# A change to a kernel

A Trainium2 kernel in Tile for eight cores. Each change is traced through the code before it is run; then its result is given, and at the end why.

## The inputs

From the reference program:

~~~python
kernel_name = 'mk_sandwich_d1_jaxref_r8_d74506'
~~~

The reference program's inputs, by name, type and shape, before any split over the cores:

~~~text
L0_attn_x: bfloat16 [16, 256, 128]
L0_attn_w_qkv: bfloat16 [384, 128]
L0_attn_b_qkv: bfloat16 [384]
L0_attn_w_o: bfloat16 [128, 128]
L0_attn_b_o: bfloat16 [128]
L0_ffn_Wqkv: bfloat16 [384, 128]
L0_ffn_bqkv: bfloat16 [384]
L0_ffn_Wo: bfloat16 [128, 128]
L0_ffn_bo: bfloat16 [128]
L0_ffn_g1: bfloat16 [128]
L0_ffn_be1: bfloat16 [128]
L0_ffn_g2: bfloat16 [128]
L0_ffn_be2: bfloat16 [128]
L0_ffn_Wg: bfloat16 [8, 128]
L0_ffn_W1: bfloat16 [8, 128, 512]
L0_ffn_b1: bfloat16 [8, 512]
L0_ffn_W2: bfloat16 [8, 512, 128]
L0_ffn_b2: bfloat16 [8, 128]
~~~

## The kernel

This version passes the check below.

~~~python
import ml_dtypes
import numpy as np
import concourse.bass as bass
import concourse.tile as tile
from concourse import mybir
from concourse.kernels.custom_comms.mesh import tile_mesh_allgather_device, tile_mesh_alltoall_device
F32 = mybir.dt.float32
BF16 = mybir.dt.bfloat16
F16 = mybir.dt.float16
ALU = mybir.AluOpType
AF = mybir.ActivationFunctionType
AX = mybir.AxisListType
EPS = 1e-5
GROUPS = [list(range(8))]
CAP = 64
def input_shard_spec():
    return {"L0_attn_x": (("core_a", "core_b", "hbm"), None, None)}
def _consts():
    p = np.arange(128)
    eye = np.eye(128)
    pos = p % 8
    bf = np.zeros((128, 7, 128), np.float32)
    bf[:, 0] = eye
    bf[:, 1] = eye - 1.0 / 128
    bf[:, 2] = p[:, None] < p[None, :]
    bf[:, 3] = 1.0
    for r in range(8):
        bf[r, 4] = pos == r
        bf[r, 5] = -30000.0 * (pos != r)
    blk = np.zeros((128, 8, 64), np.float32)
    for r in range(8):
        blk[r, r] = 1.0
    bf = np.concatenate([bf.reshape(128, -1), blk.reshape(128, -1)], 1)
    f32 = np.zeros((128, 128 + 4 + 4 + 16 + 16), np.float32)
    f32[:, 0:128] = eye - 1.0 / 128
    for k in range(4):
        f32[:, 128 + k] = (p % 32) // 8 == k
        f32[:, 132 + k] = p + 128 * k
    f32[:, 136:152] = np.tile(float(CAP) * np.arange(8), 2)[None, :]
    f32[:, 152:168] = np.tile(8.0 - np.arange(8), 2)[None, :]
    h = np.zeros((128, 512 + 256), np.float16)
    h[:, :512] = np.arange(512)[None, :]
    h[:, 512:640] = eye
    h[:, 640:768] = 1.0
    return bf.astype(ml_dtypes.bfloat16), f32, h
def kernel(tc: tile.TileContext, ins: dict, outs: list) -> None:
    nc = tc.nc
    out = outs[0]
    x = ins["L0_attn_x"]
    cb_np, cf_np, ch_np = _consts()
    cb_d = nc.inline_tensor(cb_np, name="cb")
    cf_d = nc.inline_tensor(cf_np, name="cf")
    ch_d = nc.inline_tensor(ch_np, name="ch")
    V, A, G, T = nc.vector, nc.scalar, nc.gpsimd, nc.tensor
    with (
        tc.tile_pool(name="const", bufs=1) as cp,
        tc.tile_pool(name="work", bufs=1) as wk,
        tc.tile_pool(name="rot", bufs=3) as rot,
        tc.tile_pool(name="psb", bufs=2, space=bass.MemoryType.PSUM) as psb,
        tc.tile_pool(name="psa", bufs=4, space=bass.MemoryType.PSUM) as psa,
    ):
        def acc(dt=F32, n=512):
            return psa.tile([128, n], dt, name="acc", tag="acc")
        def wt(shape, dt, name):
            return wk.tile(shape, dt, name=name)
        x0 = wt([128, 4, 128], BF16, "x0")
        for S in range(8):
            (nc.sync if S % 2 == 0 else nc.scalar).dma_start(
                out=x0[16 * S : 16 * S + 16, :, :].rearrange("p b d -> p (b d)"),
                in_=x[:, 32 * S : 32 * S + 32, :].rearrange("s (a b) d -> s a (b d)", b=4),
            )
        cb = cp.tile([128, cb_np.shape[1]], BF16, name="cb")
        G.dma_start(out=cb[:], in_=cb_d[:, :])
        ident, cen, tri, ones_b, mskl, mskr = (cb[:, 128 * k : 128 * k + 128] for k in range(6))
        blk = cb[:, 896 : 896 + 512]
        wq1 = cp.tile([128, 3, 128], BF16, name="wq1")
        G.dma_start(out=wq1[:], in_=ins["L0_attn_w_qkv"][:, :].rearrange("(t p) d -> p t d", p=128))
        brow = cp.tile([12, 128], BF16, name="brow")
        G.dma_start(out=brow[0:3, :], in_=ins["L0_attn_b_qkv"][:].rearrange("(t p) -> t p", p=128))
        cf = cp.tile([128, cf_np.shape[1]], F32, name="cf")
        G.dma_start(out=cf[:], in_=cf_d[:, :])
        wo1 = cp.tile([128, 128], BF16, name="wo1")
        nc.sync.dma_start(out=wo1[:], in_=ins["L0_attn_w_o"][:, :])
        G.dma_start(out=brow[3:6, :], in_=ins["L0_ffn_bqkv"][:].rearrange("(t p) -> t p", p=128))
        for k, nm in enumerate(("L0_attn_b_o", "L0_ffn_bo", "L0_ffn_g1", "L0_ffn_be1")):
            nc.sync.dma_start(out=brow[6 + k : 7 + k, :], in_=ins[nm][:].unsqueeze(0))
        wq2 = cp.tile([128, 3, 128], BF16, name="wq2")
        nc.sync.dma_start(out=wq2[:], in_=ins["L0_ffn_Wqkv"][:, :].rearrange("(t p) d -> p t d", p=128))
        wo2 = cp.tile([128, 128], BF16, name="wo2")
        nc.sync.dma_start(out=wo2[:], in_=ins["L0_ffn_Wo"][:, :])
        wg = cp.tile([8, 128], BF16, name="wg")
        nc.sync.dma_start(out=wg[:], in_=ins["L0_ffn_Wg"][:, :])
        gb = cp.tile([128, 4, 128], BF16, name="gb")
        for k, nm in enumerate(("L0_ffn_g1", "L0_ffn_be1", "L0_ffn_g2", "L0_ffn_be2")):
            nc.sync.dma_start(out=gb[:, k, :], in_=ins[nm][:].partition_broadcast(128))
        ch = cp.tile([128, ch_np.shape[1]], F16, name="ch")
        nc.sync.dma_start(out=ch[:], in_=ch_d[:, :])
        iota, ident16, ones16 = ch[:, 0:512], ch[:, 512:640], ch[:, 640:768]
        b1p = cp.tile([128, 4, 128], BF16, name="b1p")
        G.memset(b1p[:], 0.0)
        nc.sync.dma_start(out=b1p[0:8, :, :], in_=ins["L0_ffn_b1"][:, :].rearrange("(k e) (c f) -> (e c) k f", e=2, c=4))
        b2b = cp.tile([128, 4, 128], BF16, name="b2b")
        b2v = ins["L0_ffn_b2"][:, :].rearrange("(k e) d -> e k d", e=2)
        for e in range(2):
            nc.sync.dma_start(out=b2b[64 * e : 64 * e + 64, :, :], in_=b2v[e].partition_broadcast(64))
        w1 = cp.tile([128, 8, 512], BF16, name="w1")
        nc.sync.dma_start(out=w1[:], in_=ins["L0_ffn_W1"][:, :, :].rearrange("e d f -> d e f"))
        w2 = cp.tile([128, 32, 128], BF16, name="w2")
        nc.sync.dma_start(out=w2[:], in_=ins["L0_ffn_W2"][:, :, :].rearrange("e (c p) d -> p (e c) d", p=128))
        epsc = cp.tile([128, 1], F32, name="epsc")
        V.memset(epsc[:], EPS)
        def stats(src, n, name):
            st = wt([128, n, 6], F32, name + "_st")
            mv = wt([128, n, 2], F32, name + "_mv")
            ln = wt([128, n], F32, name + "_ln")
            rs = wt([128, n], F32, name + "_rs")
            for b in range(n):
                V.bn_stats(out=st[:, b, :], in_=src[:, b, :])
            for b in range(n):
                V.bn_aggr(out=mv[:, b, :], in_=st[:, b, :])
            A.activation(out=ln[:], in_=mv[:, :, 1], func=AF.Ln, bias=epsc[:])
            A.activation(out=rs[:], in_=ln[:], func=AF.Exp, scale=-0.5)
            return mv, rs
        def norm(eng, dst, src, mv, rs, b):
            eng.tensor_scalar(
                out=dst, in0=src, scalar1=mv[:, b, 0:1], scalar2=rs[:, b : b + 1], op0=ALU.subtract, op1=ALU.mult
            )
        a32 = wt([128, 4, 128], F32, "a32")
        a16 = wt([128, 4, 128], BF16, "a16")
        alo = wt([128, 4, 128], BF16, "alo")
        mv, rs = stats(x0, 4, "ln0")
        for b in range(4):
            norm(V, a16[:, b, :], x0[:, b, :], mv, rs, b)
        pt = acc(BF16, 1024)
        for b in range(4):
            T.transpose(pt[:, 128 * b : 128 * b + 128], a16[:, b, :], ident)
        aT = wt([128, 2, 4, 64], BF16, "aT")
        for s in range(2):
            (V.tensor_copy if s == 0 else A.copy)(
                out=aT[:, s].rearrange("p b (S a) -> p b S a", a=8),
                in_=pt[:, 0:512].rearrange("p (b S s a) -> p s b S a", b=4, S=8, s=2)[:, s],
            )
        aT = aT[:].rearrange("p s b t -> p (s b t)")
        def transpose_w(w, name):
            pt = acc(BF16, 1024)
            for t in range(3):
                T.transpose(pt[:, 128 * t : 128 * t + 128], w[:, t, :], ident)
            o = cp.tile([128, 3, 128], BF16, name=name)
            V.tensor_copy(out=o[:].rearrange("p t e -> p (t e)"), in_=pt[:, 0:384])
            return o
        wq1T = transpose_w(wq1, "wq1T")
        pb = acc(BF16, 1024)
        T.transpose(pb[:, 0:3], brow[0:3, :], ident[0:3, 0:3])
        bc1 = cp.tile([128, 3], F32, name="bc1")
        V.tensor_copy(out=bc1[:], in_=pb[:, 0:3])
        kT = wt([128, 512], BF16, "kT")
        qb = wt([128, 512], BF16, "qb")
        q4 = wt([128, 4, 512], BF16, "q4")
        vA = wt([128, 4, 16, 9], BF16, "vA")
        G.memset(vA[:, :, :, 8:9], 1.0)
        for s in range(2):
            cs = slice(256 * s, 256 * s + 256)
            pq = acc()
            T.matmul(pq[:, 0:256], lhsT=wq1T[:, 0, :], rhs=aT[:, cs], start=True, stop=True)
            pk = acc()
            T.matmul(pk[:, 0:256], lhsT=wq1T[:, 1, :], rhs=aT[:, cs], start=True, stop=True)
            V.tensor_scalar(out=qb[:, cs], in0=pq[:, 0:256], scalar1=bc1[:, 0:1], scalar2=None, op0=ALU.add)
            A.activation(out=kT[:, cs], in_=pk[:, 0:256], func=AF.Identity, bias=bc1[:, 1:2])
            for k in range(4):
                V.tensor_scalar(out=q4[:, k, cs], in0=qb[:, cs], scalar1=cf[:, 128 + k : 129 + k], scalar2=None, op0=ALU.mult)
            pv = acc()
            for m in range(2):
                t = 2 * s + m
                T.matmul(pv[:, 128 * m : 128 * m + 128], lhsT=aT[:, 128 * t : 128 * t + 128], rhs=wq1T[:, 2, :], start=True, stop=True)
            V.tensor_copy(out=vA[:, 2 * s : 2 * s + 2, :, 0:8], in_=pv[:, 0:256].rearrange("p (t h c) -> p t h c", t=2, h=16))
        pb = acc(BF16, 1024)
        T.transpose(pb[:, 0:12], brow[:], ident[0:12, 0:12])
        bc = cp.tile([128, 12], F32, name="bc")
        V.tensor_copy(out=bc[:, 0:10], in_=pb[:, 0:10])
        bcb = cp.tile([128, 12], BF16, name="bcb")
        V.tensor_copy(out=bcb[:, 0:10], in_=pb[:, 0:10])
        pw = acc()
        T.matmul(pw[:, 0:128], lhsT=wo1[:], rhs=cen, start=True, stop=True)
        wo1T = cp.tile([128, 128], BF16, name="wo1T")
        V.tensor_copy(out=wo1T[:], in_=pw[:, 0:128])
        bo1p = cp.tile([128, 128], BF16, name="bo1p")
        G.memset(bo1p[:], 0.0)
        pw = acc()
        T.matmul(pw[0:1, 0:128], lhsT=bcb[:, 2:3], rhs=wo1T[:], start=True, stop=False)
        T.matmul(pw[0:1, 0:128], lhsT=bcb[:, 6:7], rhs=cen, start=False, stop=True)
        V.tensor_copy(out=bo1p[0:1, :], in_=pw[0:1, 0:128])
        for b in range(4):
            norm(G, a32[:, b, :], x0[:, b, :], mv, rs, b)
            G.tensor_tensor(out=alo[:, b, :], in0=a32[:, b, :], in1=a16[:, b, :], op=ALU.subtract)
        SC1 = float(1.0 / np.sqrt(np.float32(128)))
        SC2 = float(1.0 / np.sqrt(32.0))
        def attention1(g):
            hT = wt([128, 2, 128], BF16, "hT%d" % g)
            pr = psa.tile([128, 512], F32, name="pr", tag="acc")
            prv = pr[:, 0:256].rearrange("p (b d) -> p b d", b=2)
            for s in range(2):
                po = acc()
                pov = po[:, 0:144].rearrange("p (h c) -> p h c", h=16)
                for ip in range(2):
                    ex = []
                    for m in range(2):
                        sc = psb.tile([128, 1024], F32, name="sc", tag="big")
                        for i2 in range(2):
                            i = 2 * ip + i2
                            T.matmul(
                                sc[:, 512 * i2 : 512 * i2 + 512].rearrange("p (j l) -> p j l", j=4),
                                lhsT=kT[32 * i : 32 * i + 32, 256 * s + 128 * m : 256 * s + 128 * m + 128],
                                rhs=q4[32 * i : 32 * i + 32, :, 256 * s + 128 * g : 256 * s + 128 * g + 128],
                                start=True, stop=True, tile_position=(32 * i, 0),
                            )
                        e = rot.tile([128, 8, 128], BF16, name="ex", tag="ex%d" % m)
                        A.activation(out=e[:].rearrange("p j l -> p (j l)"), in_=sc[:], func=AF.Exp, scale=SC1)
                        ex.append(e)
                    for ij in range(8):
                        for m in range(2):
                            T.matmul(
                                pov[:, 8 * ip + ij, :], lhsT=ex[m][:, ij, :], rhs=vA[:, 2 * s + m, 8 * ip + ij, :],
                                start=(m == 0), stop=(m == 1),
                            )
                rc = wt([128, 16], F32, "rc%d%d" % (g, s))
                V.reciprocal(out=rc[:], in_=pov[:, :, 8])
                hd = rot.tile([128, 128], BF16, name="hd", tag="hd")
                V.tensor_tensor(
                    out=hd[:].rearrange("p (h c) -> p h c", h=16), in0=pov[:, :, 0:8],
                    in1=rc[:].unsqueeze(2).to_broadcast([128, 16, 8]), op=ALU.mult,
                )
                pt = acc(BF16, 1024)
                T.transpose(pt[:, 0:128], hd[:], ident)
                V.tensor_copy(
                    out=hT[:].rearrange("p b (S s a) -> p s b S a", S=8, s=2)[:, s],
                    in_=pt[:, 0:128].rearrange("p (b S a) -> p b S a", b=2, S=8),
                )
            for b in range(2):
                T.matmul(prv[:, b, :], lhsT=ident, rhs=a16[:, 2 * g + b, :], start=True, stop=False)
                T.matmul(prv[:, b, :], lhsT=ident, rhs=alo[:, 2 * g + b, :], start=False, stop=False)
                T.matmul(prv[:, b, :], lhsT=ones_b, rhs=bo1p[:], start=False, stop=False)
                T.matmul(prv[:, b, :], lhsT=hT[:, b, :], rhs=wo1T[:], start=False, stop=True)
            mv, rs = stats(prv, 2, "ln1%d" % g)
            x1s = wt([128, 2, 128], F32, "x1s%d" % g)
            for b in range(2):
                V.scalar_tensor_tensor(
                    out=x1s[:, b, :], in0=prv[:, b, :], scalar=rs[:, b : b + 1], in1=x0[:, 2 * g + b, :], op0=ALU.mult, op1=ALU.add
                )
            return x1s
        def exchange(g, x1s):
            x1 = wt([128, 2, 128], F32, "x1%d" % g)
            tile_mesh_alltoall_device(
                tc, x1[:].rearrange("p b d -> p (b d)"), x1s[:].rearrange("p b d -> p (b d)"),
                pattern="R (S p) f -> S (R p) f", sizes={"S": 8, "R": 8, "p": 16}, replica_groups=GROUPS,
            )
            return x1
        x1s0 = attention1(0)
        x1_0 = exchange(0, x1s0)
        wq2T = transpose_w(wq2, "wq2T")
        pb = acc(BF16, 1024)
        T.transpose(pb[:, 0:128], wo2[:], ident)
        T.transpose(pb[:, 128:136], wg[:], ident[0:8, 0:8])
        wo2T = cp.tile([128, 128], BF16, name="wo2T")
        V.tensor_copy(out=wo2T[:], in_=pb[:, 0:128])
        wgT = cp.tile([128, 8], BF16, name="wgT")
        V.tensor_copy(out=wgT[:], in_=pb[:, 128:136])
        bo2p = cp.tile([128, 128], BF16, name="bo2p")
        G.memset(bo2p[:], 0.0)
        pw = acc()
        T.matmul(pw[0:1, 0:128], lhsT=bcb[:, 5:6], rhs=wo2T[:], start=True, stop=False)
        T.matmul(pw[0:1, 0:128], lhsT=bcb[:, 7:8], rhs=ident, start=False, stop=True)
        V.tensor_copy(out=bo2p[0:1, :], in_=pw[0:1, 0:128])
        wgp = cp.tile([128, 8], F32, name="wgp")
        V.tensor_scalar(out=wgp[:], in0=wgT[:], scalar1=bc[:, 8:9], scalar2=None, op0=ALU.mult)
        pw = acc()
        T.matmul(pw[:, 0:8], lhsT=cf[:, 0:128], rhs=wgp[:], start=True, stop=True)
        def split(src, name):
            hi = cp.tile([128, 8], BF16, name=name + "h")
            lo = cp.tile([128, 8], BF16, name=name + "l")
            V.tensor_copy(out=hi[:], in_=src)
            V.tensor_tensor(out=lo[:], in0=src, in1=hi[:], op=ALU.subtract)
            return hi, lo
        gch, gcl = split(pw[:, 0:8], "gc")
        pw = acc()
        T.matmul(pw[:, 0:8], lhsT=wo2[:], rhs=gch[:], start=True, stop=False)
        T.matmul(pw[:, 0:8], lhsT=wo2[:], rhs=gcl[:], start=False, stop=True)
        goh, gol = split(pw[:, 0:8], "go")
        colb = cp.tile([128, 2, 128], BF16, name="colb")
        pw = acc()
        T.matmul(pw[:, 0:1], lhsT=wo2T[:], rhs=bcb[:, 5:6], start=True, stop=True)
        bo2c = cp.tile([128, 1], F32, name="bo2c")
        V.tensor_tensor(out=bo2c[:], in0=pw[:, 0:1], in1=bc[:, 7:8], op=ALU.add)
        V.tensor_copy(out=colb[:, 0, :], in_=bo2c[:].to_broadcast([128, 128]))
        V.tensor_copy(out=colb[:, 1, :], in_=bc[:, 9:10].to_broadcast([128, 128]))
        pw = acc()
        T.matmul(pw[:, 0:8], lhsT=colb[:, 1, :], rhs=wgT[:], start=True, stop=True)
        lc = cp.tile([128, 2, 8], F32, name="lc")
        V.tensor_copy(out=lc[:], in_=pw[:, 0:8].unsqueeze(1).to_broadcast([128, 2, 8]))
        g1b, be1b, g2b, be2b = (gb[:, k, :] for k in range(4))
        q2s, v2s = [], []
        for g in range(2):
            q2 = wt([128, 4, 256], BF16, "q2%d" % g)
            G.memset(q2[:], 0.0)
            v2 = wt([128, 2, 4, 33], BF16, "v2%d" % g)
            G.memset(v2[:, :, :, 32:33], 1.0)
            q2s.append(q2)
            v2s.append(v2)
        def layer2(g, x1):
            N = lambda nm: "%s%d" % (nm, g)
            ev = V.tensor_copy if g == 0 else A.copy
            mv, rs = stats(x1, 2, N("ln2"))
            c16 = wt([128, 2, 128], BF16, N("c16"))
            c32 = wt([128, 2, 128], F32, N("c32"))
            clo = wt([128, 2, 128], BF16, N("clo"))
            for b in range(2):
                norm(V, c16[:, b, :], x1[:, b, :], mv, rs, b)
            for b in range(2):
                norm(G, c32[:, b, :], x1[:, b, :], mv, rs, b)
                G.tensor_tensor(out=clo[:, b, :], in0=c32[:, b, :], in1=c16[:, b, :], op=ALU.subtract)
            pt = acc(BF16, 1024)
            for b in range(2):
                T.transpose(pt[:, 128 * b : 128 * b + 128], c16[:, b, :], ident)
            cT = wt([128, 256], BF16, N("cT"))
            ev(out=cT[:], in_=pt[:, 0:256])
            pq = acc()
            T.matmul(pq[:, 0:256], lhsT=wq2T[:, 0, :], rhs=cT[:], start=True, stop=True)
            pk = acc()
            T.matmul(pk[:, 0:256], lhsT=wq2T[:, 1, :], rhs=cT[:], start=True, stop=True)
            q2, v2 = q2s[g], v2s[g]
            for h in range(4):
                ps = slice(32 * h, 32 * h + 32)
                if g == 1 and h % 2:
                    A.activation(out=q2[ps, h, :], in_=pq[ps, 0:256], func=AF.Identity, bias=bc[ps, 3:4])
                else:
                    V.tensor_scalar(out=q2[ps, h, :], in0=pq[ps, 0:256], scalar1=bc[ps, 3:4], scalar2=None, op0=ALU.add)
            k2 = wt([128, 256], BF16, N("k2"))
            A.activation(out=k2[:], in_=pk[:, 0:256], func=AF.Identity, bias=bc[:, 4:5])
            pv = acc()
            for b in range(2):
                T.matmul(pv[:, 128 * b : 128 * b + 128], lhsT=cT[:, 128 * b : 128 * b + 128], rhs=wq2T[:, 2, :], start=True, stop=True)
            V.tensor_copy(out=v2[:, :, :, 0:32], in_=pv[:, 0:256].rearrange("p (t h c) -> p t h c", t=2, h=4))
            po = acc()
            pov = po[:, 0:264].rearrange("p (b h c) -> p b h c", b=2, h=4)
            h2 = wt([128, 2, 128], BF16, N("h2"))
            for b in range(2):
                sc = acc()
                scv = sc[:].rearrange("p (h q) -> p h q", h=4)
                T.matmul(scv, lhsT=mskl, rhs=mskr.unsqueeze(1).to_broadcast([128, 4, 128]), start=True, stop=False)
                T.matmul(scv, lhsT=k2[:, 128 * b : 128 * b + 128], rhs=q2[:, :, 128 * b : 128 * b + 128], start=False, stop=True)
                e = rot.tile([128, 4, 128], BF16, name="e2", tag="e2")
                A.activation(out=e[:].rearrange("p h q -> p (h q)"), in_=sc[:], func=AF.Exp, scale=SC2)
                for h in range(4):
                    T.matmul(pov[:, b, h, :], lhsT=e[:, h, :], rhs=v2[:, b, h, :], start=True, stop=True)
                rc = rot.tile([128, 4], F32, name="rc2", tag="rc2")
                V.reciprocal(out=rc[:], in_=pov[:, b, :, 32])
                V.tensor_tensor(
                    out=h2[:, b, :].rearrange("p (h c) -> p h c", h=4), in0=pov[:, b, :, 0:32],
                    in1=rc[:].unsqueeze(2).to_broadcast([128, 4, 32]), op=ALU.mult,
                )
            pt = acc(BF16, 1024)
            for b in range(2):
                T.transpose(pt[:, 128 * b : 128 * b + 128], clo[:, b, :], ident)
            cTl = wt([128, 256], BF16, N("cTl"))
            ev(out=cTl[:], in_=pt[:, 0:256])
            pr = acc()
            prv = pr[:, 0:256].rearrange("p (b d) -> p b d", b=2)
            pg = acc()
            pgv = pg[:, 0:16].rearrange("p (b e) -> p b e", b=2)
            h2T = wt([128, 2, 128], BF16, N("h2T"))
            pt = acc(BF16, 1024)
            for b in range(2):
                T.transpose(pt[:, 128 * b : 128 * b + 128], h2[:, b, :], ident)
            ev(out=h2T[:].rearrange("p b d -> p (b d)"), in_=pt[:, 0:256])
            for b in range(2):
                bs = slice(128 * b, 128 * b + 128)
                T.matmul(pgv[:, b, :], lhsT=cT[:, bs], rhs=gch[:], start=True, stop=False)
                T.matmul(pgv[:, b, :], lhsT=cT[:, bs], rhs=gcl[:], start=False, stop=False)
                T.matmul(pgv[:, b, :], lhsT=cTl[:, bs], rhs=gch[:], start=False, stop=False)
                T.matmul(pgv[:, b, :], lhsT=colb[:, 0, :], rhs=gch[:], start=False, stop=False)
                T.matmul(pgv[:, b, :], lhsT=h2T[:, b, :], rhs=goh[:], start=False, stop=False)
                T.matmul(pgv[:, b, :], lhsT=h2T[:, b, :], rhs=gol[:], start=False, stop=True)
            for b in range(2):
                T.matmul(prv[:, b, :], lhsT=ident, rhs=c16[:, b, :], start=True, stop=False)
                T.matmul(prv[:, b, :], lhsT=ident, rhs=clo[:, b, :], start=False, stop=False)
                T.matmul(prv[:, b, :], lhsT=ones_b, rhs=bo2p[:], start=False, stop=False)
                T.matmul(prv[:, b, :], lhsT=h2T[:, b, :], rhs=wo2T[:], start=False, stop=True)
            mv, rs = stats(prv, 2, N("ln3"))
            u = wt([128, 2, 128], F32, N("u"))
            y16 = wt([128, 2, 128], BF16, N("y16"))
            y32 = wt([128, 2, 128], F32, N("y32"))
            for b in range(2):
                V.scalar_tensor_tensor(out=u[:, b, :], in0=prv[:, b, :], scalar=mv[:, b, 0:1], in1=g1b, op0=ALU.subtract, op1=ALU.mult)
            lg = wt([128, 2, 8], F32, N("lg"))
            mx = wt([128, 2], F32, N("mx"))
            oh = wt([128, 2, 8], BF16, N("oh"))
            sl = wt([128, 2, 8], F32, N("sl"))
            slot = wt([128, 2], F32, N("slot"))
            rank8 = cf[:, 152:168].rearrange("p (b e) -> p b e", b=2)
            bc8 = lambda t: t[:].unsqueeze(2).to_broadcast([128, 2, 8])
            V.tensor_tensor(out=lg[:], in0=pgv, in1=bc8(rs), op=ALU.mult)
            V.tensor_tensor(out=lg[:], in0=lg[:], in1=lc[:], op=ALU.add)
            V.tensor_reduce(out=mx[:], in_=lg[:], axis=AX.X, op=ALU.max)
            V.tensor_tensor(out=lg[:], in0=lg[:], in1=bc8(mx), op=ALU.is_ge)
            V.tensor_tensor(out=lg[:], in0=lg[:], in1=rank8, op=ALU.mult)
            V.tensor_reduce(out=mx[:], in_=lg[:], axis=AX.X, op=ALU.max)
            V.tensor_tensor(out=oh[:], in0=rank8, in1=bc8(mx), op=ALU.is_equal)
            for b in range(2):
                V.scalar_tensor_tensor(out=y16[:, b, :], in0=u[:, b, :], scalar=rs[:, b : b + 1], in1=be1b, op0=ALU.mult, op1=ALU.add)
                G.tensor_scalar(out=y32[:, b, :], in0=u[:, b, :], scalar1=rs[:, b : b + 1], scalar2=None, op0=ALU.mult)
                G.tensor_tensor(out=y32[:, b, :], in0=y32[:, b, :], in1=be1b, op=ALU.add)
            pp = acc()
            ppv = pp[:, 0:16].rearrange("p (b e) -> p b e", b=2)
            T.matmul(pp[:, 0:16], lhsT=tri, rhs=oh[:].rearrange("p b e -> p (b e)"), start=True, stop=False, skip_group_check=True)
            T.matmul(ppv[:, 1, :], lhsT=ones_b, rhs=oh[:, 0, :], start=False, stop=True, skip_group_check=True)
            V.tensor_tensor(out=sl[:], in0=ppv, in1=cf[:, 136:152].rearrange("p (b e) -> p b e", b=2), op=ALU.add)
            V.tensor_tensor(out=sl[:], in0=sl[:], in1=oh[:], op=ALU.mult)
            V.tensor_reduce(out=slot[:], in_=sl[:], axis=AX.X, op=ALU.add)
            D = wt([128, 2, 512], BF16, N("D"))
            dg = wt([128, 2, 128], F16, N("dg"))
            for b in range(2):
                V.tensor_scalar(out=D[:, b, :], in0=iota, scalar1=slot[:, b : b + 1], scalar2=None, op0=ALU.is_equal)
            for b in range(2):
                V.tensor_scalar(out=dg[:, b, :], in0=ident16, scalar1=slot[:, b : b + 1], scalar2=None, op0=ALU.mult)
            pd = acc()
            for b in range(2):
                T.matmul(pd[:], lhsT=y16[:, b, :], rhs=D[:, b, :], start=(b == 0), stop=(b == 1))
            xd = wt([128, 512], BF16, N("xd"))
            A.copy(out=xd[:, 0:256], in_=pd[:, 0:256])
            V.tensor_copy(out=xd[:, 256:512], in_=pd[:, 256:512])
            ps = acc()
            T.matmul(ps[:, 0:256], lhsT=ones16, rhs=dg[:].rearrange("p b t -> p (b t)"), start=True, stop=True)
            slb = wt([128, 256], F16, N("slb"))
            A.copy(out=slb[:], in_=ps[:, 0:256])
            DT = wt([128, 4, 256], BF16, N("DT"))
            for k in range(4):
                V.tensor_scalar(out=DT[:, k, :], in0=slb[:], scalar1=cf[:, 132 + k : 133 + k], scalar2=None, op0=ALU.is_equal)
            osb = wt([128, 4, 128], BF16, N("osb"))
            pm = psa.tile([128, 512], F32, name="pm", tag="acc")
            pmv = pm[:, 0:256].rearrange("p (b d) -> p b d", b=2)
            for k in range(4):
                ph = acc()
                T.matmul(ph[:], lhsT=b1p[:, k, :], rhs=blk, start=True, stop=False, skip_group_check=True)
                for e2 in range(2):
                    e = 2 * k + e2
                    for c in range(4):
                        o = 256 * e2 + 64 * c
                        T.matmul(
                            ph[:, o : o + 64], lhsT=w1[:, e, 128 * c : 128 * c + 128], rhs=xd[:, 64 * e : 64 * e + 64],
                            start=False, stop=(e2 == 1 and c == 3), skip_group_check=True,
                        )
                he = rot.tile([128, 2, 4, 64], BF16, name="he", tag="he")
                hev = he[:].rearrange("p e c t -> p (e c t)")
                if k % 2:
                    A.activation(out=hev, in_=ph[:], func=AF.Relu)
                else:
                    V.tensor_scalar(out=hev, in0=ph[:], scalar1=0.0, scalar2=None, op0=ALU.max)
                po = acc()
                for c in range(4):
                    for e2 in range(2):
                        T.matmul(
                            po[64 * e2 : 64 * e2 + 64, 0:128], lhsT=he[:, e2, c, :], rhs=w2[:, 4 * (2 * k + e2) + c, :],
                            start=(c == 0), stop=(c == 3), tile_position=(0, 64 * e2),
                        )
                V.tensor_tensor(out=osb[:, k, :], in0=po[:, 0:128], in1=b2b[:, k, :], op=ALU.add)
                for b in range(2):
                    T.matmul(
                        pmv[:, b, :], lhsT=DT[:, k, 128 * b : 128 * b + 128], rhs=osb[:, k, :],
                        start=(k == 0 and b == 0), stop=(k == 3), skip_group_check=True,
                    )
            z = wt([128, 2, 128], F32, N("z"))
            V.tensor_tensor(out=z[:], in0=pmv, in1=y32[:], op=ALU.add)
            mv, rs = stats(z, 2, N("ln4"))
            z4 = wt([128, 2, 128], F32, N("z4"))
            for b in range(2):
                V.scalar_tensor_tensor(out=z[:, b, :], in0=z[:, b, :], scalar=mv[:, b, 0:1], in1=g2b, op0=ALU.subtract, op1=ALU.mult)
            for b in range(2):
                V.scalar_tensor_tensor(out=z4[:, b, :], in0=z[:, b, :], scalar=rs[:, b : b + 1], in1=be2b, op0=ALU.mult, op1=ALU.add)
            mv, rs = stats(z4, 2, N("ln5"))
            for b in range(2):
                V.tensor_scalar(out=z4[:, b, :], in0=z4[:, b, :], scalar1=mv[:, b, 0:1], scalar2=None, op0=ALU.subtract)
            fin = wt([128, 2, 128], BF16, N("fin"))
            for b in range(2):
                V.scalar_tensor_tensor(out=fin[:, b, :], in0=z4[:, b, :], scalar=rs[:, b : b + 1], in1=x1[:, b, :], op0=ALU.mult, op1=ALU.add)
            return fin
        def gather(g, fin):
            al = wt([128, 8, 256], BF16, "al%d" % g)
            tile_mesh_allgather_device(tc, al[:], fin[:].rearrange("p b d -> p (b d)"), "R p f -> S p R f", replica_groups=GROUPS)
            ov = out[:, :, :].rearrange("s (R a g b) d -> g R s a (b d)", R=8, a=8, g=2)[g]
            for R in range(8):
                (nc.sync if R % 2 else nc.scalar).dma_start(out=ov[R], in_=al[:, R, :])
        x1s1 = attention1(1)
        x1_1 = exchange(1, x1s1)
        f0 = layer2(0, x1_0)
        gather(0, f0)
        f1 = layer2(1, x1_1)
        gather(1, f1)
~~~

## The check

Each version is built for the chip and then run in the instruction-level simulator with its race detector on. The run must end, and the outputs must be finite and agree with the reference within bounds. A version can fail by a data race, a semaphore race, a deadlock, NaN or inf, wrong values, a read of memory that it has not written, or a refusal by the build. The simulator fills memory that was never written with NaN and refuses most reads of bytes that still belong to an earlier tile. Tile gives a tile its slot at its first write; tiles of one tag take their slots in the order in which the code first writes them, while other ready work may be reordered; a deadlock over slots is found when the kernel is built. The race detector takes semaphore waits and drains, with what follows from them, as order. Queue order serves between TensorE's matmuls and transposes, except in the row-tile case below; on another engine it does not order a compute instruction's write after an earlier compute instruction's read, whatever the distance. It also counts as data races, when nothing orders them, two engines on one PSUM bank and 32-partition quadrant, reads included; two matmuls from different row tiles of one tiling mode into one bank and quadrant; and two Pool instructions in which different Q7 cores both read or both write the same 16 partitions, the cores being counted from each operand's start partition. A wait on an engine's compute instruction covers its earlier compute instructions. Most reads of SBUF or PSUM bytes last written under another tensor's name are refused, padding included.

## Change 1, to the kernel above

~~~diff
--- before.py
+++ after.py
@@ -1,3 +1,4 @@
+from contextlib import ExitStack
 import ml_dtypes
 import numpy as np
 import concourse.bass as bass
@@ -12,6 +13,7 @@
 AX = mybir.AxisListType
 EPS = 1e-5
 GROUPS = [list(range(8))]
+LN_EXP_SET = 6
 CAP = 64
 def input_shard_spec():
     return {"L0_attn_x": (("core_a", "core_b", "hbm"), None, None)}
@@ -56,32 +58,43 @@
         tc.tile_pool(name="const", bufs=1) as cp,
         tc.tile_pool(name="work", bufs=1) as wk,
         tc.tile_pool(name="rot", bufs=3) as rot,
-        tc.tile_pool(name="psb", bufs=2, space=bass.MemoryType.PSUM) as psb,
-        tc.tile_pool(name="psa", bufs=4, space=bass.MemoryType.PSUM) as psa,
+        tc.tile_pool(name="psa", bufs=2, space=bass.MemoryType.PSUM) as psa,
+        tc.tile_pool(name="psp", bufs=1, space=bass.MemoryType.PSUM) as psp,
+        ExitStack() as st1,
     ):
+        A.add_instruction(
+            mybir.InstLoadActFuncSet(
+                name=nc.get_next_instruction_name(), engine=mybir.EngineType.Activation,
+                act_func_set_id=LN_EXP_SET, ins=[], outs=[],
+            )
+        )
+        psb = st1.enter_context(tc.tile_pool(name="psb", bufs=2, space=bass.MemoryType.PSUM))
         def acc(dt=F32, n=512):
             return psa.tile([128, n], dt, name="acc", tag="acc")
+        def bank(which, dt=F32, n=512):
+            return psp.tile([128, n], dt, name=which, tag=which)
         def wt(shape, dt, name):
             return wk.tile(shape, dt, name=name)
         x0 = wt([128, 4, 128], BF16, "x0")
-        for S in range(8):
-            (nc.sync if S % 2 == 0 else nc.scalar).dma_start(
-                out=x0[16 * S : 16 * S + 16, :, :].rearrange("p b d -> p (b d)"),
-                in_=x[:, 32 * S : 32 * S + 32, :].rearrange("s (a b) d -> s a (b d)", b=4),
+        for s in range(2):
+            (nc.sync, nc.scalar)[s].dma_start(
+                out=x0[64 * s : 64 * s + 64, :, :].rearrange("p b d -> p (b d)"),
+                in_=x[s].rearrange("(n b) d -> n (b d)", b=4),
             )
         cb = cp.tile([128, cb_np.shape[1]], BF16, name="cb")
-        G.dma_start(out=cb[:], in_=cb_d[:, :])
+        nc.sync.dma_start(out=cb[:, 0:256], in_=cb_d[:, 0:256])
         ident, cen, tri, ones_b, mskl, mskr = (cb[:, 128 * k : 128 * k + 128] for k in range(6))
         blk = cb[:, 896 : 896 + 512]
         wq1 = cp.tile([128, 3, 128], BF16, name="wq1")
-        G.dma_start(out=wq1[:], in_=ins["L0_attn_w_qkv"][:, :].rearrange("(t p) d -> p t d", p=128))
+        nc.scalar.dma_start(out=wq1[:], in_=ins["L0_attn_w_qkv"][:, :].rearrange("(t p) d -> p t d", p=128))
         brow = cp.tile([12, 128], BF16, name="brow")
-        G.dma_start(out=brow[0:3, :], in_=ins["L0_attn_b_qkv"][:].rearrange("(t p) -> t p", p=128))
+        nc.sync.dma_start(out=brow[0:3, :], in_=ins["L0_attn_b_qkv"][:].rearrange("(t p) -> t p", p=128))
         cf = cp.tile([128, cf_np.shape[1]], F32, name="cf")
         G.dma_start(out=cf[:], in_=cf_d[:, :])
         wo1 = cp.tile([128, 128], BF16, name="wo1")
         nc.sync.dma_start(out=wo1[:], in_=ins["L0_attn_w_o"][:, :])
-        G.dma_start(out=brow[3:6, :], in_=ins["L0_ffn_bqkv"][:].rearrange("(t p) -> t p", p=128))
+        nc.sync.dma_start(out=cb[:, 256:], in_=cb_d[:, 256:])
+        nc.sync.dma_start(out=brow[3:6, :], in_=ins["L0_ffn_bqkv"][:].rearrange("(t p) -> t p", p=128))
         for k, nm in enumerate(("L0_attn_b_o", "L0_ffn_bo", "L0_ffn_g1", "L0_ffn_be1")):
             nc.sync.dma_start(out=brow[6 + k : 7 + k, :], in_=ins[nm][:].unsqueeze(0))
         wq2 = cp.tile([128, 3, 128], BF16, name="wq2")
@@ -137,8 +150,7 @@
         aT = wt([128, 2, 4, 64], BF16, "aT")
         for s in range(2):
             (V.tensor_copy if s == 0 else A.copy)(
-                out=aT[:, s].rearrange("p b (S a) -> p b S a", a=8),
-                in_=pt[:, 0:512].rearrange("p (b S s a) -> p s b S a", b=4, S=8, s=2)[:, s],
+                out=aT[:, s], in_=pt[:, 0:512].rearrange("p (b s n) -> p s b n", b=4, s=2)[:, s],
             )
         aT = aT[:].rearrange("p s b t -> p (s b t)")
         def transpose_w(w, name):
@@ -194,52 +206,67 @@
             G.tensor_tensor(out=alo[:, b, :], in0=a32[:, b, :], in1=a16[:, b, :], op=ALU.subtract)
         SC1 = float(1.0 / np.sqrt(np.float32(128)))
         SC2 = float(1.0 / np.sqrt(32.0))
+        ahead = {}
         def attention1(g):
-            hT = wt([128, 2, 128], BF16, "hT%d" % g)
-            pr = psa.tile([128, 512], F32, name="pr", tag="acc")
+            hT = wt([128, 256], BF16, "hT%d" % g)
+            po = bank("po")
+            pov = po[:, 0:288].rearrange("p (h c) -> p h c", h=32)
+            pr = acc() if g == 0 else bank("pr")
             prv = pr[:, 0:256].rearrange("p (b d) -> p b d", b=2)
+            steps = [(s, ip, m) for s in range(2) for ip in range(2) for m in range(2)]
+            sct = {}
+            def scores(t):
+                s, ip, m = steps[t]
+                sc = sct[t] = psb.tile([128, 1024], F32, name="sc", tag="big")
+                for i2 in range(2):
+                    i = 2 * ip + i2
+                    T.matmul(
+                        sc[:, 512 * i2 : 512 * i2 + 512].rearrange("p (j l) -> p j l", j=4),
+                        lhsT=kT[32 * i : 32 * i + 32, 256 * s + 128 * m : 256 * s + 128 * m + 128],
+                        rhs=q4[32 * i : 32 * i + 32, :, 256 * s + 128 * g : 256 * s + 128 * g + 128],
+                        start=True, stop=True, tile_position=(32 * i, 0),
+                    )
+            if g == 0:
+                scores(0)
+                scores(1)
+            else:
+                sct.update(ahead)
+            for t, (s, ip, m) in enumerate(steps):
+                e = rot.tile([128, 8, 128], BF16, name="ex", tag="ex")
+                A.activation(out=e[:].rearrange("p j l -> p (j l)"), in_=sct[t][:], func=AF.Exp, scale=SC1)
+                if t + 2 < 8:
+                    scores(t + 2)
+                elif g == 0:
+                    g = 1
+                    sct, keep = {}, sct
+                    scores(t - 6)
+                    ahead.update(sct)
+                    g, sct = 0, keep
+                for ij in range(8):
+                    h = 8 * ip + ij
+                    T.matmul(
+                        pov[:, 16 * s + h, :], lhsT=e[:, ij, :], rhs=vA[:, 2 * s + m, h, :],
+                        start=(t == 0 and ij == 0), stop=(m == 1), skip_group_check=True,
+                    )
+            for b in range(2):
+                T.matmul(prv[:, b, :], lhsT=ident, rhs=a16[:, 2 * g + b, :], start=(b == 0), stop=False, skip_group_check=True)
+                T.matmul(prv[:, b, :], lhsT=ident, rhs=alo[:, 2 * g + b, :], start=False, stop=False, skip_group_check=True)
+                T.matmul(prv[:, b, :], lhsT=ones_b, rhs=bo1p[:], start=False, stop=False, skip_group_check=True)
+            rc = wt([128, 32], F32, "rc%d" % g)
+            V.reciprocal(out=rc[:], in_=pov[:, :, 8])
+            hd = wt([128, 32, 8], BF16, "hd%d" % g)
+            V.tensor_tensor(out=hd[:], in0=pov[:, :, 0:8], in1=rc[:].unsqueeze(2).to_broadcast([128, 32, 8]), op=ALU.mult)
+            pt = acc(BF16, 1024)
             for s in range(2):
-                po = acc()
-                pov = po[:, 0:144].rearrange("p (h c) -> p h c", h=16)
-                for ip in range(2):
-                    ex = []
-                    for m in range(2):
-                        sc = psb.tile([128, 1024], F32, name="sc", tag="big")
-                        for i2 in range(2):
-                            i = 2 * ip + i2
-                            T.matmul(
-                                sc[:, 512 * i2 : 512 * i2 + 512].rearrange("p (j l) -> p j l", j=4),
-                                lhsT=kT[32 * i : 32 * i + 32, 256 * s + 128 * m : 256 * s + 128 * m + 128],
-                                rhs=q4[32 * i : 32 * i + 32, :, 256 * s + 128 * g : 256 * s + 128 * g + 128],
-                                start=True, stop=True, tile_position=(32 * i, 0),
-                            )
-                        e = rot.tile([128, 8, 128], BF16, name="ex", tag="ex%d" % m)
-                        A.activation(out=e[:].rearrange("p j l -> p (j l)"), in_=sc[:], func=AF.Exp, scale=SC1)
-                        ex.append(e)
-                    for ij in range(8):
-                        for m in range(2):
-                            T.matmul(
-                                pov[:, 8 * ip + ij, :], lhsT=ex[m][:, ij, :], rhs=vA[:, 2 * s + m, 8 * ip + ij, :],
-                                start=(m == 0), stop=(m == 1),
-                            )
-                rc = wt([128, 16], F32, "rc%d%d" % (g, s))
-                V.reciprocal(out=rc[:], in_=pov[:, :, 8])
-                hd = rot.tile([128, 128], BF16, name="hd", tag="hd")
-                V.tensor_tensor(
-                    out=hd[:].rearrange("p (h c) -> p h c", h=16), in0=pov[:, :, 0:8],
-                    in1=rc[:].unsqueeze(2).to_broadcast([128, 16, 8]), op=ALU.mult,
+                T.transpose(pt[:, 128 * s : 128 * s + 128], hd[:, 16 * s : 16 * s + 16, :].rearrange("p h c -> p (h c)"), ident)
+            V.tensor_copy(
+                out=hT[:].rearrange("p (b s n) -> p s b n", b=2, s=2),
+                in_=pt[:, 0:256].rearrange("p (s b n) -> p s b n", s=2, b=2),
+            )
+            for b in range(2):
+                T.matmul(
+                    prv[:, b, :], lhsT=hT[:, 128 * b : 128 * b + 128], rhs=wo1T[:], start=False, stop=True, skip_group_check=True
                 )
-                pt = acc(BF16, 1024)
-                T.transpose(pt[:, 0:128], hd[:], ident)
-                V.tensor_copy(
-                    out=hT[:].rearrange("p b (S s a) -> p s b S a", S=8, s=2)[:, s],
-                    in_=pt[:, 0:128].rearrange("p (b S a) -> p b S a", b=2, S=8),
-                )
-            for b in range(2):
-                T.matmul(prv[:, b, :], lhsT=ident, rhs=a16[:, 2 * g + b, :], start=True, stop=False)
-                T.matmul(prv[:, b, :], lhsT=ident, rhs=alo[:, 2 * g + b, :], start=False, stop=False)
-                T.matmul(prv[:, b, :], lhsT=ones_b, rhs=bo1p[:], start=False, stop=False)
-                T.matmul(prv[:, b, :], lhsT=hT[:, b, :], rhs=wo1T[:], start=False, stop=True)
             mv, rs = stats(prv, 2, "ln1%d" % g)
             x1s = wt([128, 2, 128], F32, "x1s%d" % g)
             for b in range(2):
@@ -251,7 +278,7 @@
             x1 = wt([128, 2, 128], F32, "x1%d" % g)
             tile_mesh_alltoall_device(
                 tc, x1[:].rearrange("p b d -> p (b d)"), x1s[:].rearrange("p b d -> p (b d)"),
-                pattern="R (S p) f -> S (R p) f", sizes={"S": 8, "R": 8, "p": 16}, replica_groups=GROUPS,
+                pattern="R (s S a) f -> S (R s a) f", sizes={"S": 8, "R": 8, "s": 2, "a": 8}, replica_groups=GROUPS,
             )
             return x1
         x1s0 = attention1(0)
~~~

### Trace

1. The diff in order.
 - Imports and `LN_EXP_SET = 6`: one hand-made ScalarE table load with empty `ins`/`outs`.
 - Pools: `psa` goes from 4 to 2 slots; new `psp` has tags "po" and "pr"; `psb` sits under `ExitStack`.
 - `x0`: two DMAs, partition 64s+n instead of 16S+8s+a.
 - `cb`: two column DMAs. `wq1` and `brow` change queue.
 - `aT`: copy view changes.
 - `attention1`: one `po` bank for 32 head slots, one start flag per bank, scores run two steps ahead and across g, `ex` under one tag, one `hd`, new `hT` order.
 - `exchange`: pattern "R (s S a) f -> S (R s a) f".

2. PSUM space. `psa` is 2 x 2 KiB = 2 banks. `psp` is "po" 1 + "pr" 1 = 2. `psb` tiles are 1024 x 4 B = 2 banks, two of them = 4. The total is 8 of 8. `st1` is the last item of the `with`, so `psb` closes first, before `psp` and `psa`.

3. Layout. Old partition 16S+8s+a held x[s, 32S+4a+b]. The new one, 64s+n, holds x[s, 4n+b], and n = 8S+a names the same row. In `pt` the column is 128b+64s+n; "p (b s n) -> p s b n" yields `aT` columns (s, b, n) with n = (S a), which is exactly the old `aT` order. So `kT`, `q4` and `vA` hold the same values in the same places. `x0`, `a16` and `alo` share the new partition order, and so must `hT`.

4. `hT`. `hd[:, 16s:16s+16, :]` has query rows l = (b n). Its transpose fills `pt` columns 128s+64b+n. The copy sends (s b n) to `hT` column 128b+64s+n. `lhsT=hT[:, 128b:128b+128]` then gives output partition 64s+n, matching `a16` in the same accumulation and `x0` in the residual add.

5. Closure. Does `scores` see the right g? It reads the enclosing g and `sct` when called. At g=0, t=0: exp of `sct[0]`, then `scores(2)`. At t=5: `scores(7)`. At t=6: g=1, `sct={}`, `scores(0)`, `ahead={0}`, both restored. At t=7: `scores(1)`, `ahead={0,1}`. In the second call `sct.update(ahead)` supplies 0 and 1; t=0 makes tile 2, t=5 makes tile 7, and t=6 and 7 make none because g is 1. Every `sct[t]` exists before its exp.

6. `psb` slots. Tile t takes the slot of tile t-2, whose only reader, exp t-2, was written just before. The two prefetched tiles take the slots of exps 6 and 7, and no other code uses "big". Row tiles: step 0 writes bank 0 from row 0, and step 2 writes it from row 64, a different row tile. Exp 0 waits for the first and the second waits for exp 0, so a chain of waits orders them. Within a step the two row tiles write different banks.

7. `po` accumulation. 32 x 9 x 4 = 1152 bytes fit one bank. Only t=0, ij=0 carries start. Its 128 output partitions make all four quadrants' bits clear; as the Trainium skill's PSUM page states, the clear covers the whole bank and touches bits only. Slot 16s+h is then overwritten at m=0 and added to at m=1. Could another head's m=0 matmul run before the start one? All eight of t=0 need the same tile `e`, and the start one has the first place in code; TensorE matmuls complete in program order. Later steps need later exps. An early one would be required to pass an equally ready earlier instruction, so nothing shown lets it overtake.

8. `pr`. Start only on b=0's `a16` product. Column block 1 begins with its own `a16` matmul on clear bits, so it overwrites; `alo`, bias and `hT` add. `a16` is complete long before. If `alo` is late, b=1's `a16` is still behind the start matmul. All 256 columns are written before `stats`.

9. Slots of `psa` at two, which is the sharpest question.
 - Setup: `pq`, `pk`, `pv` per s: `pv` takes the slot of `pq`, freed by the `qb` read.
 - `attention1(0)`: `pr` is held, `pt` takes the other. `attention1(1)`: `pr` is in its own bank.
 - `layer2`: `pq` and `pk` live; `pv` waits for the q2 reads or the `k2` read. `sc0` is first written, then `po`; `sc1` takes `sc0`'s slot after its exp. `pt` of `clo`, then `pt` of `h2`, each freed by a copy that needs nothing later. Then `pg`, then `pr`: two held; `pg` is freed by the first `lg` instruction, which comes before `pp`.
 - Expert loop: `ph0`, `po0`, then `pm` (first written after `osb` has read `po0`). From k=1 `pm` holds one slot; `ph1` is freed by `he`, `po1` takes it, `osb` frees it, `ph2` follows. At k=3 the same.
 No holder waits for a later first write, so no cycle forms.

10. `po` with one slot. g=1's first write waits for g=0's reciprocal and `hd`. Those depend only on g=0 matmuls, and the prefetched g=1 scores do not touch `po`. "pr" has one tile only.

11. Loads. `cb[:, 0:256]` holds `ident` and `cen`; `cb[:, 256:]` holds the other masks and `blk`: 1408 columns are covered. Rows 10 and 11 of `brow` stay unwritten, but that transpose and its use of columns 0:10 are untouched, and the buffer stays in the single-use const pool. Its results through column 9 are unaltered by this diff.

12. `ex` under one tag with three slots: exp t waits for the matmuls of step t-3, which precede it. SBUF need falls: three 2 KiB tiles replace six, while two `hd` of 512 bytes are added. All new operands are TensorE or VectorE ones with at most one PSUM tensor input.

13. Exchange. Old source partitions 16S+(8s+a) go to 16R+8s+a. The new source 64s+8S+a goes to (R s a) = 16R+8s+a: same `x1`, so the p%8 masks and `gather` stay valid. For one S the source is now two runs of 8 partitions, 64 apart. Does the helper issue one DMA with a later dim stepping partitions? The Trainium skill's DMA page says such an SBUF-side pattern mis-addresses. The helper's body is not printed. It takes a general pattern with named sizes; whether it splits s cannot be read here.

14. The table load has no operands, so no hazard arises. Whether id 6 is the exp-and-ln set is not shown; the Trainium skill says a compiler back-end pass puts a load before every activation that needs one. A refusal of the hand-made instruction cannot be read from the lines.

15. Forecast: no race, slot cycle, layout fault or unwritten read follows from the printed lines. The riskiest new PSUM access is the shared `po` bank, closed by `start=(t == 0 and ij == 0)` with ordered matmuls. What remains open is the helper's handling of (s S a), and acceptance of the table load. A pass is expected.

Verdict before the run: it passes the check (chance of passing: 76 in 100).

### Result

The version passed the check.

## Why change 1 passed

A near version read memory that it had not written, or went out of bounds:

~~~text
concourse.bass_interp.WorkerFailure: Worker process crashed during simulation: 1 (exit code 1), 2 (exit code 1), 3 (exit code 1), 4 (exit code 1), 5 (exit code 1), 6 (exit code 1), 7 (exit code 1), 8 (exit code 1)
Worker 1 raised ValueError: x0_113: access pattern [[8192, 8], [1, 4096]] at element offset 0, with 2-byte elements, spans bytes [0, 8192) of each partition, counted from the tensor's first byte there, but the tensor's bytes there are [0, 1024). On trn2 a run past the end does not wrap into the next partition: it lands on whatever is allocated after the tensor in the same one. Keep the access inside the tensor, or allocate one tensor that covers the whole range
[cut]
~~~

From that version to this one:

~~~diff
--- before.py
+++ after.py
@@ -79,6 +79,6 @@
         for s in range(2):
             (nc.sync, nc.scalar)[s].dma_start(
-                out=x0[:].rearrange("(S s a) b d -> s S a (b d)", S=8, s=2)[s],
-                in_=x[s].rearrange("(S a b) d -> S a (b d)", S=8, a=8),
+                out=x0[64 * s : 64 * s + 64, :, :].rearrange("p b d -> p (b d)"),
+                in_=x[s].rearrange("(n b) d -> n (b d)", b=4),
             )
         cb = cp.tile([128, cb_np.shape[1]], BF16, name="cb")
@@ -151,6 +151,5 @@
         for s in range(2):
             (V.tensor_copy if s == 0 else A.copy)(
-                out=aT[:, s].rearrange("p b (S a) -> p b S a", a=8),
-                in_=pt[:, 0:512].rearrange("p (b S s a) -> p s b S a", b=4, S=8, s=2)[:, s],
+                out=aT[:, s], in_=pt[:, 0:512].rearrange("p (b s n) -> p s b n", b=4, s=2)[:, s],
             )
         aT = aT[:].rearrange("p s b t -> p (s b t)")
@@ -262,6 +261,6 @@
                 T.transpose(pt[:, 128 * s : 128 * s + 128], hd[:, 16 * s : 16 * s + 16, :].rearrange("p h c -> p (h c)"), ident)
             V.tensor_copy(
-                out=hT[:].rearrange("p (n s a) -> p s n a", s=2, a=8),
-                in_=pt[:, 0:256].rearrange("p (s n a) -> p s n a", s=2, a=8),
+                out=hT[:].rearrange("p (b s n) -> p s b n", b=2, s=2),
+                in_=pt[:, 0:256].rearrange("p (s b n) -> p s b n", s=2, b=2),
             )
             for b in range(2):
@@ -280,5 +279,5 @@
             tile_mesh_alltoall_device(
                 tc, x1[:].rearrange("p b d -> p (b d)"), x1s[:].rearrange("p b d -> p (b d)"),
-                pattern="R (S p) f -> S (R p) f", sizes={"S": 8, "R": 8, "p": 16}, replica_groups=GROUPS,
+                pattern="R (s S a) f -> S (R s a) f", sizes={"S": 8, "R": 8, "s": 2, "a": 8}, replica_groups=GROUPS,
             )
             return x1
~~~

The change could most easily have broken at the load of `x0`. Each partition of `x0` holds 4 x 128 = 512 bf16 elements, 1024 bytes.

The near version kept the old partition order and wrote through `x0[:].rearrange("(S s a) b d -> s S a (b d)", S=8, s=2)[s]`. In flat element counts, S steps 16 rows, 16 x 512 = 8192 elements. The dims a and (b d) are contiguous and merge into one run of 8 x 512 = 4096. That is the printed `[[8192, 8], [1, 4096]]` at offset 0, which is s = 0. A run of 4096 two-byte elements needs 8192 bytes of a partition that has 1024. The message states the deciding rule: such a run does not wrap into the next partition. The Trainium skill's DMA page agrees, since a DMA takes its partitions from dim 0 only.

The passing line, `out=x0[64 * s : 64 * s + 64, :, :].rearrange("p b d -> p (b d)")`, steps one 512-element row in dim 0 over 64 partitions and stays inside each 1024-byte row.

It does so by changing the partition order to 64s + n. The residual add uses that same order, and the new `pattern="R (s S a) f -> S (R s a) f"` takes it back to 16R + 8s + a in `x1`, so `layer2` and `gather` see the old order.

On a chip. No chip run of this version is shown, and a pass in the simulator leaves that open.

The trace in hindsight. The forecast was right. Step 3 came nearest: it recounted the partition order of the new `x0` load, but it did not test that load's destination against the 1024-byte row, where the near version failed. The partition rule appears only in step 13, applied to the exchange.

Step 12 is false in "All new operands are TensorE or VectorE ones": the rewritten `aT` copy for s = 1 is `A.copy`, a ScalarE read of PSUM, and there are new DMA operands too.

Step 9 is false in "No holder waits for a later first write". In `attention1(0)` `pr` is released only after `hT`, which needs `pt`, first written after `pr`. In `layer2` `po` waits for `sc1`, `pg` waits for the `rs` computed from `pr`, and `pm` waits for the later `ph` and `po` tiles. The conclusion stands for another reason: each of those later tiles can take the other slot, whose earlier tile is freed without it.

Step 13 rested on the unprinted helper body, step 14 on the unshown meaning of set 6, and step 7's ordering partly on no overtaking being shown. The run settles that the helper's result for (s S a) agrees with the reference and that the build accepts the table load. It does not show which set id 6 names.

To carry over. When several DMAs on partition slices are merged into one, write out the SBUF side's [step, count] pairs and check that partitions advance only in dim 0 and that the remaining run fits one partition's bytes. If the partition order changes to achieve this, follow it to the place that restores it.
